# A change to a kernel

A Trainium2 kernel in raw Bass. Each change is traced through the code before it is run; then its result is given, and at the end why.

## The inputs

The reference program's inputs, by name, type and shape:

~~~text
x: float32 [1, 128, 128]
ctx_768: float32 [1, 2048, 96]
mask_BxS2_bk0: bool [1, 2048]
mask_BxS2_bf1: bool [1, 2048]
L0_xattn_Wq: float32 [128, 1024]
L0_xattn_Wk: float32 [96, 1024]
L0_xattn_Wv: float32 [96, 1024]
L0_xattn_Wo: float32 [1024, 128]
L0_xattn_bo: float32 [128]
L0_attn_Wa_w: float32 [32, 128]
L0_attn_Wa_b: float32 [32]
L0_attn_B_w: float32 [32, 128]
L0_attn_C_w: float32 [128, 32]
L0_attn_D_w: float32 [128, 128]
L0_ffn_gate_w: float32 [128, 8]
L0_ffn_gate_b: float32 [8]
L0_ffn_w1: float32 [8, 128, 512]
L0_ffn_b1: float32 [8, 512]
L0_ffn_w2: float32 [8, 512, 128]
L0_ffn_b2: float32 [8, 128]
L1_xattn_Wq: float32 [128, 128]
L1_xattn_bq: float32 [128]
L1_xattn_Wk: float32 [96, 128]
L1_xattn_bk: float32 [128]
L1_xattn_Wv: float32 [96, 128]
L1_xattn_bv: float32 [128]
L1_xattn_Wo: float32 [128, 128]
L1_xattn_bo: float32 [128]
L1_attn_in_proj_w: float32 [512, 128]
L1_attn_conv_w: float32 [256, 4]
L1_attn_conv_b: float32 [256]
L1_attn_x_proj_w: float32 [33, 256]
L1_attn_A_log: float32 [256, 16]
L1_attn_D_param: float32 [256]
L1_attn_dt_w: float32 [256, 1]
L1_attn_dt_b: float32 [256]
L1_attn_out_w: float32 [128, 256]
L1_attn_ln_g: float32 [256]
L1_attn_ln_b: float32 [256]
L1_ffn_gate_w: float32 [64, 128]
L1_ffn_gate_bias: float32 [64]
L1_ffn_eg_w: float32 [64, 64, 128]
L1_ffn_eu_w: float32 [64, 64, 128]
L1_ffn_ed_w: float32 [64, 128, 64]
L1_ffn_sg_w: float32 [128, 128]
L1_ffn_su_w: float32 [128, 128]
L1_ffn_sd_w: float32 [128, 128]
L2_xattn_ln_x_g: float32 [96]
L2_xattn_ln_x_b: float32 [96]
L2_xattn_ln_l_g: float32 [128]
L2_xattn_ln_l_b: float32 [128]
L2_xattn_qn_g: float32 [64]
L2_xattn_kn_g: float32 [64]
L2_xattn_Wq: float32 [128, 128]
L2_xattn_Wkv: float32 [256, 96]
L2_xattn_Wlkv: float32 [256, 128]
L2_xattn_Wo: float32 [128, 128]
L2_xattn_bo: float32 [128]
L2_attn_Wq: float32 [128, 128]
L2_attn_bq: float32 [128]
L2_attn_Wk: float32 [128, 128]
L2_attn_bk: float32 [128]
L2_attn_Wv: float32 [128, 128]
L2_attn_bv: float32 [128]
L2_attn_Wo: float32 [128, 128]
L2_attn_bo: float32 [128]
L2_ffn_router_w: float32 [32, 128]
L2_ffn_expert_weights: float32 [32, 128, 128]
L3_xattn_Wq: float32 [128, 128]
L3_xattn_Wk: float32 [96, 128]
L3_xattn_Wv: float32 [96, 128]
L3_xattn_Wo: float32 [128, 128]
L3_attn_Wq: float32 [128, 128]
L3_attn_Wk: float32 [128, 128]
L3_attn_Wv: float32 [128, 128]
L3_ffn_kernel: bfloat16 [128, 128]
L3_ffn_input_scale: float32 [1]
L3_ffn_kernel_scale: float32 [1]
L3_ffn_bias: bfloat16 [128]
~~~

## The kernel

This version passes the check below. Parts that the changes do not touch are left out, as marked.

~~~python
from contextlib import ExitStack
import concourse.bass as bass
from concourse import mybir
F32 = mybir.dt.float32
F32R = mybir.dt.float32r
BF16 = mybir.dt.bfloat16
FP8 = mybir.dt.float8e4
U8 = mybir.dt.uint8
ALU = mybir.AluOpType
ACT = mybir.ActivationFunctionType
AX = mybir.AxisListType
T = 128
D = 128
C = 96
S = 2048
NC = S // 128
H = 16
# ... lines 18 to 35 left out
SPEC_CTX = [("wk1", C, D), ("wv1", C, D), ("bk1", D, 1)]
# ... lines 37 to 47 left out
SPEC_L3 = [("wq", D, D), ("wk", C, D), ("wv", C, D), ("wo", D, D), ("sqT", D, D), ("skT", D, D), ("svT", D, D)]
def perceiver(nc, a, out):
    ctx = ExitStack()
    with ctx:
        sems = {}
        def sem(name):
            if name not in sems:
                sems[name] = ctx.enter_context(nc.semaphore(name))
            return sems[name]
        def sb(name, shape, dt=F32):
            return ctx.enter_context(nc.sbuf_tensor(name, shape, dt))
        lay = {}
        for key, spec in (("ctx", SPEC_CTX), ("x0", SPEC_X0), ("l0", SPEC_L0), ("l1", SPEC_L1),
# ... lines 61 to 66 left out
        ctxT = sb("ctxT", [128, S])
        ctx1 = sb("ctx1", [128, NC, C + 1])
        qs = sb("qs", [128, H * T], BF16)
        with nc.sbuf_tensor("ctxR", [C, S], F32R) as ctxR, nc.sbuf_tensor("qkR", [C, H * T], F32R) as qkR:
            pass
        v3 = sb("v3", [128, NC, D])
        v1 = sb("v1", [128, NC, D])
        packs = {k: sb("pack_" + k, [128, lay[k][1]]) for k in ("ctx", "l0", "l1", "l2", "l3")}
        def w(key, name, rows=None):
            r, at, cols = lay[key][0][name]
            t = r32 if key == "x0" else packs[key]
            return t[0:r, at:at + cols]
# ... lines 79 to 89 left out
        m8 = sb("m8", [128, H])
        m4 = sb("m4", [128, 4])
# ... lines 92 to 101 left out
        nclamp = sb("nclamp", [128, 1])
# ... lines 103 to 128 left out
        ps = ctx.enter_context(nc.psum_tensor("ps", [128, 4096], F32))
        def bank(i, n=1):
            return ps[:, 512 * i:512 * (i + n)]
# ... lines 132 to 134 left out
        block = ctx.enter_context(nc.Block())
        chain = {"dve": 0, "act": 0, "pool": 0}
        def dve_then(ins):
            chain["dve"] += 1
            ins.then_inc(sem("dve_step"), 1)
            nc.vector.wait_ge(sem("dve_step"), chain["dve"])
# ... lines 141 to 144 left out
        def pool_then(ins):
            chain["pool"] += 1
            ins.then_inc(sem("pool_step"), 1)
            nc.gpsimd.wait_ge(sem("pool_step"), chain["pool"])
        V, A, PE, G = nc.vector, nc.scalar, nc.tensor, nc.gpsimd
# ... lines 150 to 163 left out
        def norm_act(k):
            A.wait_ge(sem("ln_stats"), k + 1)
            act_then(A.activation(lnv[:, :], mv[:, 1:2], ACT.Ln, bias=eps[:, :]))
            A.activation(rstd[:, :], lnv[:, :], ACT.Exp, scale=-0.5).then_inc(sem("ln_rstd"), 1)
        def norm_pe(k):
            PE.wait_ge(sem("ln_xn"), k + 1)
            PE.transpose(bank(7)[:, 0:128], xn[:, :], ident[:, :]).then_inc(sem("ln_t"), 1)
            PE.wait_ge(sem("ln_xnT"), turned(k))
        def top_k(n, k, dst):
            width = n + 8 - k
            dve_then(V.memset(lw[:, n:width], SENT))
            dve_then(V.max(top[:, :], lw[:, 0:width]))
            dve_then(V.memset(top2[:, :], SENT))
            dve_then(V.tensor_copy(top2[:, 0:k], top[:, 0:k]))
            dve_then(V.match_replace(lr[:, 0:width], top2[:, :], lw[:, 0:width], TAKEN))
            dve_then(V.tensor_tensor(dst, lr[:, 0:n], lw[:, 0:n], ALU.not_equal))
        def split_dve(src, t1, t2, part):
            dve_then(V.tensor_copy(part(0), src))
            dve_then(V.tensor_tensor(t1, src, part(0), ALU.subtract))
            dve_then(V.tensor_copy(part(1), t1))
            dve_then(V.tensor_tensor(t2, t1, part(1), ALU.subtract))
# ... lines 185 to 191 stand in the diff
            res = t[:, 2048:4096]
            parts = t[:, 4096:7168].bitcast(BF16).rearrange("p (i s) -> p i s", i=3)
            return kt, res, parts
# ... lines 195 to 203 stand in the diff
                mm = PE.matmul(ps[:, 512 * first + 128 * i:512 * first + 128 * i + 128],
                               ctxT[0:C, 128 * c:128 * c + 128], wv, start=True, stop=True)
            mm.then_inc(sem("v_mm"), 1)
        V3_PARTS = (range(12, NC), range(0, 12))
        def values3_act(part, first):
            A.wait_ge(sem("v_mm"), 2 + part)
# ... lines 210 to 220 stand in the diff
            pool_then(G.tensor_copy(parts[:, 0, :], kt))
            pool_then(G.tensor_tensor(res, kt, parts[:, 0, :], ALU.subtract))
            pool_then(G.tensor_copy(parts[:, 1, :], res))
            pool_then(G.tensor_tensor(kt, res, parts[:, 1, :], ALU.subtract))
            G.tensor_copy(parts[:, 2, :], kt).then_inc(sem("k_parts"), 1)
        def stack_keys_sync(n):
            _, _, parts = kv_views(n)
            sy = nc.sync
            sy.wait_ge(sem("k_parts"), n + 1)
            sy.dma_start(k_scr[n].rearrange("i p s -> p i s"), parts).then_inc(sem("d_kscr"), 16)
            sy.wait_ge(sem("d_kscr"), 16 * (n + 1))
            for r in range(9):
                src = k_scr[n, r % 3].rearrange("(h d) s -> d h s", h=H)
                if n == 1 and r == 0:
                    sy.wait_ge(sem("x2_done"), 1)
                sy.dma_start(KS[SHIFT + HD * r:SHIFT + HD * (r + 1), :, :], src).then_inc(sem("d_ks"), 16)
        def stack_queries_pe(n, j):
            PE.wait_ge(sem("q_parts"), n + 1)
            rows = slice(32 * j, 32 * j + 32)
            for hh in range(QH):
                for i in range(3):
                    at = 2 * 3 * HD - 3 * HD * i
                    mm = PE.matmul(bank(j)[0:KROWS, 128 * hh:128 * hh + 128], qsel[rows, hh, at:at + KROWS],
                                   qpart[rows, i, :], start=(i == 0), stop=(i == 2), tile_position=(32 * j, 0))
            mm.then_inc(sem("q_stack"), 1)
        def stack_queries_act(n):
            for j in range(4):
                A.wait_ge(sem("q_stack"), 4 * n + j + 1)
                A.activation(qs[0:KROWS, 512 * j:512 * j + 512], bank(j)[0:KROWS, :], ACT.Copy)\
                    .then_inc(sem("qs"), 1)
        def selection_dve():
            dve_then(V.tensor_reduce(sel32[:, :], identb[:, :].rearrange("p (g n) -> p n g", g=4)[:, 0:16, :],
                                     AX.X, ALU.max))
            dve_then(V.memset(qsel[:, :, :], 0.0))
            for r in range(3):
                at = SHIFT + 2 * 3 * HD + HD * r
                dve_then(V.tensor_reduce(qsel[:, :, at:at + HD],
                                         identb[:, :].rearrange("p (g j d) -> p j d g", g=4, j=QH), AX.X, ALU.max))
        NA, NB = 32, 64
        PBUFS = 4
# ... lines 261 to 266 stand in the diff
                PE.wait_ge(sem("at_max"), NA * k + a - 1)
            if a % 8 == 0 and a:
                PE.wait_ge(sem("at_shift"), 4 * k + a // 8)
                if k == 1:
                    PE.wait_ge(sem("at_clipE"), a // 8)
            rows = KROWS + (k == 2)
            for j in range(2):
                key = 1024 * half + 512 * j
                out_ = bank(4 + 2 * (a % 2) + j)
                if k == 0:
                    mm = PE.matmul(out_, qkR[:, 128 * h:128 * h + 128], ctxR[:, key:key + 512], start=True, stop=True)
                else:
                    mm = PE.matmul(out_, QS[0:rows, h, :], KS[0:rows, h, key:key + 512], start=True, stop=True)
            mm.then_inc(sem("at_a"), 1)
        def shift_pe(k, g):
            PE.wait_ge(sem("at_neg"), 4 * k + g + 1)
            if k == 0:
                PE.transpose(bank(4)[0:C + H, 0:128], nmx[:, :], ident[:, :]).then_inc(sem("at_negT"), 1)
            else:
                PE.transpose(bank(4).bitcast(BF16)[0:SHIFT, 0:128], npart[:, :, :].rearrange("p i h -> p (i h)"),
                             identb[:, :]).then_inc(sem("at_negT"), 1)
        def clip_bound_pe(g):
            PE.wait_ge(sem("at_shift"), 4 + g + 1)
            PE.matmul(bank(5), KS[0:SHIFT, 0, 0:128], qs[0:SHIFT, 512 * g:512 * g + 512], start=True, stop=True)\
                .then_inc(sem("at_clipM"), 1)
        def scores_pe(k, b):
            g, c = b // NC, b % NC
# ... lines 294 to 303 stand in the diff
            else:
                rows = KROWS + (k == 2)
                for hh in range(QH):
                    h = QH * g + hh
                    mm = PE.matmul(bank(2 + b % 2)[:, 128 * hh:128 * hh + 128],
                                   KS[0:rows, h, 128 * c:128 * c + 128], QS[0:rows, h, :], start=True, stop=True)
# ... lines 310 to 316 stand in the diff
            if k == 0:
                for hh in range(QH):
                    mm = PE.matmul(acc[:, 97 * hh:97 * hh + 97], p[:, 128 * hh:128 * hh + 128], ctx1[:, c, :],
                                   start=(c == 0 and hh == 0), stop=(c == NC - 1), skip_group_check=True)
            else:
                v = v1 if k == 1 else v3
                for t in range(4):
                    mm = PE.matmul(acc[32 * t:32 * t + 32, 0:256],
                                   v[:, c, 32 * g:32 * g + 32] if t < 2 else ones[:, 0:32],
                                   p[:, 256 * (t % 2):256 * (t % 2) + 256], start=(c == 0), stop=(c == NC - 1),
                                   tile_position=(0, 32 * t), skip_group_check=True)
            mm.then_inc(sem("at_pv"), 1)
        def core_pe(k, extra):
            for a in range(8):
                if k and a % 2 == 0:
                    stack_queries_pe(k - 1, a // 2)
# ... lines 333 to 338 stand in the diff
            if k == 1:
                clip_bound_pe(0)
            scores_pe(k, 0)
            scores_pe(k, 1)
            for b in range(NB):
                g, c = b // NC, b % NC
                if b + 2 < NB:
                    scores_pe(k, b + 2)
                if c == 0 and g == 0 and k == 1:
                    PE.wait_ge(sem("v_ev"), 1)
                if c == 0 and g == 0 and k == 2:
                    PE.wait_ge(sem("v_ev"), 3)
                if g < 3 and c < 8:
                    max_unit_pe(k, 8 * (g + 1) + c)
                products_pe(k, b)
                if g < 3 and c == 9:
                    shift_pe(k, g + 1)
                if g < 3 and c == 11 and k == 1:
                    clip_bound_pe(g + 1)
                extra(g, c)
# ... lines 359 to 381 stand in the diff
                V.tensor_reduce(pm[:, a:a + 1], bank(4 + 2 * (a % 2), 2), AX.X, ALU.max, negate=True)\
                    .then_inc(sem("at_max"), 1)
            def negated(g):
                V.wait_ge(sem("at_max"), NA * k + 8 * (g + 1))
                pairs = pm[:, 8 * g:8 * g + 8].rearrange("p (h i) -> p h i", i=2)
                q = slice(QH * g, QH * g + QH)
                if k == 0:
                    V.tensor_reduce(nmx[:, C + QH * g:C + QH * g + QH], pairs, AX.X, ALU.min)\
                        .then_inc(sem("at_neg"), 1)
                    return
                dve_then(V.tensor_reduce(nm[:, q], pairs, AX.X, ALU.min))
                if k == 1:
                    dve_then(V.tensor_scalar(nm[:, q], nm[:, q], CLAMP, -CLAMP, ALU.min, ALU.max))
                split_dve(nm[:, q], r1[:, 0:QH], r2[:, 0:QH], lambda i: npart[:, i, q])
                V.tensor_copy(npart[:, 2, q], r2[:, 0:QH]).then_inc(sem("at_neg"), 1)
            def shift(g):
                V.wait_ge(sem("at_negT"), 4 * k + g + 1)
                lo, n = (C, H) if k == 0 else (0, SHIFT)
                src = bank(4) if k == 0 else bank(4).bitcast(BF16)
                dst = QK[:, 512 * g:512 * g + 512].rearrange("p (h q) -> p h q", h=QH) if k == 0 \
                    else QS[:, QH * g:QH * g + QH, :]
                V.tensor_tensor(dst[lo:lo + n, :, :],
# ... lines 404 to 418 stand in the diff
                if k == 0:
                    o = acc[:, 0:388].rearrange("p (h c) -> p h c", h=QH)
                    dve_then(V.reciprocal(rec[:, QH * g:QH * g + QH], o[:, :, C]))
                    V.tensor_tensor(o0[:, QH * g:QH * g + QH, :], o[:, :, 0:C],
                                    rec[:, QH * g:QH * g + QH].unsqueeze(2).to_broadcast([128, QH, C]), ALU.mult)\
                        .then_inc(sem("at_o"), 1)
                    return
                gr = slice(32 * g, 32 * g + 32)
                for t in range(4):
                    dst = num if t < 2 else den
                    i = V.tensor_tensor(dst[gr, 256 * (t % 2):256 * (t % 2) + 256].rearrange("p (j q) -> p j q", j=2),
                                        acc[32 * t:32 * t + 32, 0:256].rearrange("p (j q) -> p j q", j=2),
                                        m4[gr, 2 * (t % 2):2 * (t % 2) + 2].unsqueeze(2).to_broadcast([32, 2, 128]),
                                        ALU.mult)
                i.then_inc(sem("at_o"), 1)
            for a in range(8):
                reduce_max(a)
# ... lines 436 to 446 stand in the diff
                    negated(g + 1)
                if g < 3 and c == 10:
                    shift(g + 1)
                if c == 4 and g:
                    results(g - 1)
                extra(g, c)
            results(3)
        def nothing(g, c):
            pass
        def narrow_pe(n):
            key = "l1" if n == 0 else "l3"
            PE.matmul(bank(4)[:, 0:128], w(key, "wq"), xnT[:, :], start=True, stop=True)\
                .then_inc(sem("nq_mm"), 1)
            PE.wait_ge(sem("d_ks"), 16 * 9 * (n + 1))
            PE.wait_ge(sem("ks_ones"), n + 1)
            if n == 1:
                PE.wait_ge(sem("d_mask3"), 32)
            core_pe(n + 1, nothing)
            PE.wait_ge(sem("n_att"), n + 1)
            mm = PE.matmul(bank(2)[:, 0:128], attT[:, :], w(key, "wo"), start=True, stop=(n == 1))
            if n == 0:
                mm = PE.matmul(bank(2)[:, 0:128], ones[0:1, :], w(key, "bo"), start=False, stop=True)
            mm.then_inc(sem("n_out"), 1)
        def narrow_act(n):
            stack_queries_act(n)
            core_act(n + 1)
        def narrow_dve(n):
# ... lines 474 to 483 left out
            dve_then(V.tensor_reduce(r1[:, :], den.rearrange("p (j q) -> p q j", j=4), AX.X, ALU.add))
            dve_then(V.reciprocal(r1[:, :], r1[:, :]))
            dve_then(V.tensor_reduce(att[:, :], num.rearrange("p (j q) -> p q j", j=4), AX.X, ALU.add))
# ... lines 487 to 514 left out
            for h in range(QH * g, QH * g + QH):
                mm = PE.matmul(bank(x0_bank_W[g])[0:DH0, 128 * (h % 4):128 * (h % 4) + 128], wv0[:, h, :],
                               oT[:, h, :], start=True, stop=True)
            mm.then_inc(sem("x0_vT"), 1)
        def x0_out_pe(g):
            PE.wait_ge(sem("x0_vTe"), g + 1)
            if g == 0:
                PE.wait_ge(sem("x0_oTe"), 3)
            for h in range(QH * g, QH * g + QH):
                PE.matmul(bank(6)[:, 0:128], vT[:, h, :], wo0[:, h, :], start=(h == 0), stop=False,
                          skip_group_check=True)
        def x0_extra_pe(g, c):
            if g == 3 and c in (1, 3, 5):
                x0_turn_pe((c - 1) // 2)
            if g == 3 and c in (7, 9, 11):
                x0_values_pe((c - 7) // 2)
            if g == 3 and c in (13, 14, 15):
                x0_out_pe(c - 13)
        def x0_pe():
            PE.wait_ge(sem("d_x0"), 16)
            for h in range(H):
                mm = PE.matmul(bank(h // 4)[0:DH0, 128 * (h % 4):128 * (h % 4) + 128],
# ... lines 537 to 543 stand in the diff
                    PE.wait_ge(sem("x0_qe"), h // 4 + 1)
                mm = PE.matmul(bank(4 + h // 4)[0:C, 128 * (h % 4):128 * (h % 4) + 128], wkT[:, h, :],
                               q0T[:, 128 * h:128 * h + 128], start=True, stop=True)
                if h % 4 == 3:
                    mm.then_inc(sem("x0_qk"), 1)
            PE.wait_ge(sem("x0_qkR"), 4)
            PE.wait_ge(sem("ctxR"), 1)
            PE.wait_ge(sem("d_ctx1"), 16)
            core_pe(0, x0_extra_pe)
            x0_turn_pe(3)
            x0_values_pe(3)
            x0_out_pe(3)
            PE.matmul(bank(6)[:, 0:128], ones[0:1, :], w("x0", "bo"), start=False, stop=True,
                      skip_group_check=True).then_inc(sem("x0_out"), 1)
        def x0_act():
            for g in range(4):
# ... lines 560 to 565 stand in the diff
                fp8_weights_dve()
            if g == 3 and c in (6, 8, 10):
                x0_turn_dve((c - 6) // 2)
            if g == 3 and c in (11, 13, 15):
                x0_values_dve((c - 11) // 2)
        def x0_turn_dve(g):
            V.wait_ge(sem("x0_oT"), g + 1)
            V.tensor_copy(oT[:, 4 * g:4 * g + 4, :].rearrange("p h q -> p (h q)"), bank(x0_bank_T[g])[0:C, :])\
                .then_inc(sem("x0_oTe"), 1)
        def x0_values_dve(g):
            V.wait_ge(sem("x0_vT"), g + 1)
            V.tensor_copy(vT[:, 4 * g:4 * g + 4, :].rearrange("p h q -> p (h q)"), bank(x0_bank_W[g])[0:DH0, :])\
                .then_inc(sem("x0_vTe"), 1)
        def x0_dve():
            for g in range(4):
                V.wait_ge(sem("x0_q"), g + 1)
                V.tensor_scalar(q0T[:, 512 * g:512 * g + 512], bank(g)[0:DH0, :], DH0 ** -0.5, None, ALU.mult)\
                    .then_inc(sem("x0_qe"), 1)
            for g in range(4):
                V.wait_ge(sem("x0_qact"), g + 1)
                V.tensor_copy(qkR[:, 512 * g:512 * g + 512], bank(4 + g)[0:C, :]).then_inc(sem("x0_qkR"), 1)
            core_dve(0, x0_extra_dve)
            x0_turn_dve(3)
            x0_values_dve(3)
            V.wait_ge(sem("x0_out"), 1)
            dve_then(V.tensor_tensor(x[:, :], bank(6)[:, 0:128], x[:, :], ALU.add))
        sc = {"a": pbuf[0:32, 1, 0:T], "h": pbuf[0:32, 1, T:2 * T]}
        nwab = sb("nwab", [32, 1])
        def rec_pe():
            PE.wait_ge(sem("d_l0"), 16)
            PE.matmul(bank(0)[0:32, 0:128], w("l0", "waT"), xnT[:, :], start=True, stop=True)\
                .then_inc(sem("rec_mm"), 1)
            PE.matmul(bank(1)[0:32, 0:128], w("l0", "bT"), xnT[:, :], start=True, stop=True)\
                .then_inc(sem("rec_mm"), 1)
            values_pe(0, 3)
            PE.wait_ge(sem("rec_h"), 1)
            PE.matmul(bank(2)[:, 0:128], sc["h"][:, :], w("l0", "cT"), start=True, stop=False)
            PE.matmul(bank(2)[:, 0:128], xnT[:, :], w("l0", "dT"), start=False, stop=True)\
                .then_inc(sem("rec_mm"), 1)
        def rec_act():
            A.wait_ge(sem("rec_mm"), 1)
            A.wait_ge(sem("rec_nb"), 1)
            A.activation(sc["a"][:, :], bank(0)[0:32, 0:128], ACT.Exp, bias=nwab[:, :], scale=-1.0)\
                .then_inc(sem("rec_e"), 1)
            A.wait_ge(sem("v_mm"), 1)
            A.activation(v1[:, :, :].rearrange("p c d -> p (c d)"), bank(3, 4), ACT.Copy).then_inc(sem("v_ev"), 1)
# ... lines 612 to 657 left out
        def moe0_act():
            for e in range(8):
# ... lines 660 to 662 left out
                for c in range(4):
                    i = A.activation(hid[e % 2][:, 128 * c:128 * c + 128], bank(e % 2)[:, 128 * c:128 * c + 128],
                                     ACT.Relu, bias=w("l0", "b1")[:, 4 * e + c:4 * e + c + 1])
# ... lines 666 to 732 left out
        def sigmoid(dst, src, signal):
            act_then(A.activation(dst, src, ACT.Exp, scale=-1.0))
            act_then(A.activation(dst, dst, ACT.Ln, bias=one[:, :]))
            A.activation(dst, dst, ACT.Exp, scale=-1.0).then_inc(signal, 1)
        def mamba_act():
            A.wait_ge(sem("mb_mm"), 1)
            A.wait_ge(sem("mb_xin"), 1)
            A.activation(negA[:, :], w("l1", "alog"), ACT.Exp).then_inc(sem("mb_negA"), 1)
# ... lines 741 to 744 left out
            act_then(A.activation(t2, t1, ACT.Exp))
            A.activation(t2, t2, ACT.Ln, bias=one[:, :]).then_inc(sem("mb_act"), 1)
            A.wait_ge(sem("mb_conv"), 3)
            for c in range(2):
                for n in range(16):
                    i = A.activation(dA[:, c, n, :], c2(dt_)[:, c, :], ACT.Exp,
# ... lines 751 to 753 left out
            act_then(A.activation(r1[:, :], bank(1)[:, 0:128], ACT.Ln, bias=eps[:, :]))
            A.activation(r1[:, :], r1[:, :], ACT.Exp, scale=-0.5).then_inc(sem("mb_act"), 1)
        def mamba_dve():
# ... lines 757 to 799 left out
            for c in range(2):
# ... lines 801 to 808 left out
                dve_then(V.tensor_reduce(c2(y_)[:, c, :], hs[:, c, :, :].rearrange("p n t -> p t n"), AX.X, ALU.add))
# ... lines 810 to 864 left out
        def moe1_act():
            A.wait_ge(sem("m1_gate"), 1)
            A.activation(lr[:, 0:64], bank(6)[:, 128:192], ACT.Exp, scale=-1.0).then_inc(sem("m1_sig"), 1)
# ... lines 868 to 875 left out
        def moe1_dve():
# ... lines 877 to 881 left out
            dve_then(V.tensor_reduce(lw[:, 0:8], sm[:, :].rearrange("p (g e) -> p g e", g=8), AX.X, ALU.max))
# ... lines 883 to 889 left out
            dve_then(V.tensor_reduce(sc1[:, :], sm[:, :], AX.X, ALU.add))
# ... lines 891 to 935 left out
        def context_stats_pe(u):
            if u < CJ:
# ... lines 938 to 941 left out
                PE.matmul(bank(4)[0:C, :], c96[0:C, :], ctxT[0:C, chunk(u)], start=True, stop=True)\
# ... lines 943 to 975 left out
        def context_act(u):
# ... lines 977 to 980 left out
            if 0 <= j < CJ:
                A.wait_ge(sem("xa_var"), j + 1)
                act_then(A.activation(aux[0:C, chunk(j)], bank(5)[0:C, :], ACT.Ln, bias=eps[0:C, :]))
                A.activation(aux[0:C, chunk(j)], aux[0:C, chunk(j)], ACT.Exp, scale=-0.5)\
# ... lines 985 to 992 left out
            if 0 <= j < CJ:
                A.wait_ge(sem("xa_clamped"), j + 1)
                act_then(A.activation(aux[:, chunk(j)], aux[:, chunk(j)], ACT.Ln))
                A.activation(aux[:, chunk(j)], aux[:, chunk(j)], ACT.Exp, scale=-0.5)\
                    .then_inc(sem("xa_key_rstd"), 1)
        def context_first_dve(u):
# ... lines 999 to 1003 left out
            if u < CJ:
                V.wait_ge(sem("xa_mean"), u + 1)
                V.tensor_tensor(xcn[:, chunk(u)], ctxT[0:C, chunk(u)], bank(4)[0:C, :], ALU.subtract)\
# ... lines 1007 to 1046 left out
        def x2_pe():
            keys_pe(1, (0, 1))
            PE.wait_ge(sem("x2_dve"), 1)
            PE.transpose(bank(4)[:, 0:128], att[:, :], ident[:, :]).then_inc(sem("x2_mm"), 1)
            keys_pe(1, (2,))
# ... lines 1052 to 1056 left out
            keys_pe(1, (3,))
# ... lines 1058 to 1061 left out
            PE.wait_ge(sem("k_ev"), 2)
# ... lines 1063 to 1086 left out
        def x2_act():
            A.wait_ge(sem("x2_ls"), 1)
            act_then(A.activation(lnv[:, :], mv[:, 1:2], ACT.Ln, bias=eps[:, :]))
            A.activation(rstd[:, :], lnv[:, :], ACT.Exp, scale=-0.5).then_inc(sem("x2_r"), 1)
# ... lines 1091 to 1094 left out
            A.activation(aux[:, S:KQ], aux[:, S:KQ], ACT.Exp, scale=-0.5).then_inc(sem("x2_r"), 1)
            values3_act(0, 7)
            values3_act(1, 5)
            for h in range(2):
                A.wait_ge(sem("x2_m"), h + 1)
                for j in range(SJ):
                    n = min(512, KL - 512 * j)
                    if h == 1:
                        A.wait_ge(sem("x2_t"), j + 1)
                    A.activation(pp[:, chunk(j, n)], bank(j)[:, 0:n], ACT.Exp, bias=nm[:, h:h + 1],
                                 accum_out=sums[:, SJ * h + j:SJ * h + j + 1]).then_inc(sem("x2_exp"), 1)
        def x2_dve():
            dve_then(V.bn_stats(st[:, :], xn[:, :]))
            V.bn_aggr(mv[:, :], st[:, :]).then_inc(sem("x2_ls"), 1)
            V.wait_ge(sem("x2_r"), 1)
            V.wait_ge(sem("x2_ls"), 1)
            V.tensor_scalar(att[:, :], xn[:, :], mv[:, 0:1], rstd[:, :], ALU.subtract, ALU.mult)\
                .then_inc(sem("x2_dve"), 1)
            V.wait_ge(sem("x2_mm"), 1)
            V.tensor_scalar(lnT, bank(4)[:, 0:128], w("l2", "llg"), w("l2", "llb"), ALU.mult, ALU.add)\
                .then_inc(sem("x2_dve"), 1)
            V.wait_ge(sem("x2_mm"), 2)
# ... lines 1117 to 1123 stand in the diff
            V.wait_ge(sem("x2_r"), 2)
            dve_then(V.scalar_tensor_tensor(kq2[:, S:KL], kq2[:, S:KL], w("l2", "kng"), aux[:, S:KL],
                                            ALU.mult, ALU.mult))
            dve_then(V.scalar_tensor_tensor(kq2[:, KL:KQ], kq2[:, KL:KQ], w("l2", "qng"), aux[:, KL:KQ],
                                            ALU.mult, ALU.mult))
            for h in range(2):
                dve_then(V.tensor_scalar(qm[:, h, :], kq2[:, KL:KQ], mh[:, h:h + 1], 64 ** -0.5,
                                         ALU.mult, ALU.mult))
            V.sem_inc(sem("x2_dve"), 1)
            V.tensor_scalar(mrow3, mask3u[0:1, :], -1.0, BIG, ALU.add, ALU.mult).then_inc(sem("mrow3"), 1)
            def largest(h):
                V.wait_ge(sem("x2_s"), h + 1)
                V.tensor_reduce(nm[:, h:h + 1], ps[:, 0:KL], AX.X, ALU.max, negate=True).then_inc(sem("x2_m"), 1)
            largest(0)
            for h in range(2):
                for i in range(SJ):
                    V.wait_ge(sem("x2_t"), SJ * h + i + 1)
                    if h == 1 and i == 0:
                        V.wait_ge(sem("x2_mm"), 4)
                    n = min(4, 17 - 4 * i)
                    V.tensor_copy(ppT[:, 4 * i:4 * i + n, :].rearrange("p c q -> p (c q)"),
# ... lines 1145 to 1149 left out
                dve_then(V.tensor_reduce(sc1[:, :], sums[:, SJ * h:SJ * h + SJ], AX.X, ALU.add))
# ... lines 1151 to 1179 left out
        def lin_act():
            A.wait_ge(sem("li_dve"), 1)
            A.activation(fe[:, 0:128], fe[:, 0:128], ACT.Exp).then_inc(sem("li_act"), 1)
            A.wait_ge(sem("li_dve"), 2)
            A.activation(fe[:, 128:256], fe[:, 128:256], ACT.Exp).then_inc(sem("li_act"), 1)
        def lin_dve():
# ... lines 1186 to 1198 left out
            dve_then(V.tensor_tensor(kvm[:, 0:128].rearrange("p (h d) -> p h d", h=H),
                                     bank(3)[:, 0:128].rearrange("p (h d) -> p h d", h=H),
                                     m8[:, :].unsqueeze(2).to_broadcast([128, H, HD]), ALU.mult))
            dve_then(V.tensor_copy(sc1[:, :], bank(3)[:, 128:129]))
            V.tensor_scalar(kvm[:, 128:144], m8[:, :], sc1[:, :], None, ALU.mult).then_inc(sem("li_dve"), 1)
# ... lines 1204 to 1224 left out
        def moe2_act():
            A.wait_ge(sem("m2_s"), 1)
            A.activation(sm[:, 0:32], bank(7)[:, 128:160], ACT.Exp, bias=nm[:, 0:1], accum_out=sc1[:, :])\
                .then_inc(sem("m2_e"), 1)
        def moe2_dve():
            V.wait_ge(sem("m2_gate"), 1)
            V.tensor_reduce(nm[:, 0:1], bank(7)[:, 128:160], AX.X, ALU.max, negate=True).then_inc(sem("m2_s"), 1)
# ... lines 1232 to 1277 left out
        def self_act():
            for g in range(4):
                A.wait_ge(sem("sa_less"), g + 1)
                A.activation(s3[:, chunk(g)], s3[:, chunk(g)], ACT.Exp).then_inc(sem("sa_exp"), 1)
# ... lines 1282 to 1286 left out
        def self_dve():
# ... lines 1288 to 1291 left out
            def own_keys(g):
                V.tensor_tensor(heads(kbd[:, chunk(g)]), bank(1)[:, 0:128].unsqueeze(1).to_broadcast([128, QH, 128]),
                                m8[:, QH * g:QH * g + QH].unsqueeze(2).to_broadcast([128, QH, 128]), ALU.mult)\
                    .then_inc(sem("sa_k"), 1)
            def less_maxima(g):
                V.wait_ge(sem("sa_s"), g + 1)
                q = slice(QH * g, QH * g + QH)
                dve_then(V.tensor_reduce(nm[:, q], heads(bank(4 + g)), AX.X, ALU.max))
# ... lines 1300 to 1365 left out
        def _(sy):
            load(sy, x[:, :], a["x"], "x")
            load(sy, ctxT[0:C, :], a["ctxT"], "ctxT")
            load(sy, packs["ctx"][:, :], a["pack_ctx"], "ctx")
            load(sy, r32[:, 0:H * DH0], a["pack_x0"][:, 0:H * DH0], "x0")
            load(sy, r32[:, H * DH0:lay["x0"][1]], a["pack_x0"][:, H * DH0:], "x0r")
            load(sy, ctx1[:, :, 0:C], a["ctx"].rearrange("(c p) n -> p c n", p=128), "ctx1")
# ... lines 1373 to 1391 left out
            load(sy, mrow8, a["mask2"], "m8")
# ... lines 1393 to 1402 left out
        def _(g):
            pool_then(G.memset(ident[:, :], 0.0))
            pool_then(G.affine_select(out=ident[:, :], in_=ident[:, :], compare_op=ALU.not_equal, fill=1.0,
                                      base=0, pattern=[[-1, 128]], channel_multiplier=1))
            pool_then(G.memset(one[:, :], 1.0))
            pool_then(G.memset(eps[:, :], EPS))
            G.sem_inc(sem("consts"), 1)
            pool_then(G.memset(identb[:, :], 0.0))
            pool_then(G.affine_select(out=identb[:, :], in_=identb[:, :], compare_op=ALU.not_equal, fill=1.0,
                                      base=0, pattern=[[-1, 128]], channel_multiplier=1))
            pool_then(G.memset(ones[:, :], 1.0))
            pool_then(G.memset(c96[:, :], 1.0 / C))
            pool_then(G.memset(c256[:, :], 1.0 / 256))
            pool_then(G.memset(ctx1[:, :, C:C + 1], 1.0))
            pool_then(G.memset(ctxT[C:128, :], 1.0))
            pool_then(G.memset(nmx[:, :], 0.0))
            pool_then(G.memset(nclamp[:, :], -CLAMP))
            pool_then(G.memset(npart[:, :, :], 0.0))
            pool_then(G.memset(m16[:, :], 0.0))
            for b in (0, 16, 32, 96):
                pool_then(G.affine_select(out=m16[:, :], in_=m16[:, :], compare_op=ALU.not_equal, fill=1.0,
                                          base=-b, pattern=[[-1, H]], channel_multiplier=1))
            for t, wd, n, v, inner in ((m8, HD, H, 1.0, 1), (mh, 64, 2, 1.0, 1), (half64, 64, 2, 1.0 / 64, 64)):
                pool_then(G.memset(t[:, :], v))
                view = t[:, :].rearrange("p (h i) -> p h i", h=n)
                pool_then(G.affine_select(out=view, in_=view, compare_op=ALU.is_ge, fill=0.0, base=0,
                                          pattern=[[-wd, n], [0, inner]], channel_multiplier=1))
                pool_then(G.affine_select(out=view, in_=view, compare_op=ALU.is_ge, fill=0.0, base=wd - 1,
                                          pattern=[[wd, n], [0, inner]], channel_multiplier=-1))
            G.sem_inc(sem("consts"), 1)
# ... lines 1433 to 1438 stand in the diff
                pool_then(G.tensor_copy(bc_w[:, k, :, :, 0:16],
                                        c2(w("l1", "xpT"))[:, :, 1 + 16 * k:17 + 16 * k].unsqueeze(2)
                                        .to_broadcast([128, 2, 3, 16])))
            G.sem_inc(sem("mb_w"), 1)
            G.wait_ge(sem("d_m8"), 16)
            pool_then(G.memset(mrow[:, S:KL], 0.0))
            pool_then(G.tensor_scalar(mrow[:, 0:S], mrow8, -1.0, BIG, ALU.add, ALU.mult))
            G.sem_inc(sem("x2_mask"), 1)
            split_keys_pool(1)
            G.wait_ge(sem("x2_done"), 1)
            pool_then(G.memset(ks_region[0:SHIFT, :], TWO_ONES))
            G.sem_inc(sem("ks_ones"), 1)
        @block.scalar
        def _(act):
            A.preload_act_table_set("natural_log_exp_and_others")
# ... lines 1454 to 1460 stand in the diff
            rec_act()
            norm_act(2)
            moe0_act()
            norm_act(3)
            narrow_act(0)
            norm_act(4)
            mamba_act()
            norm_act(5)
            moe1_act()
            norm_act(6)
            x2_act()
            norm_act(7)
            lin_act()
            norm_act(8)
            moe2_act()
            norm_act(9)
            narrow_act(1)
            norm_act(10)
            self_act()
            norm_act(11)
        @block.vector
        def _(dve):
            V.wait_ge(sem("consts"), 1)
            V.wait_ge(sem("d_x"), 16)
            norm_dve(0)
            V.wait_ge(sem("consts"), 2)
            dve_then(V.tensor_reduce(m4[:, :], m8[:, :].rearrange("p (g j) -> p j g", g=4), AX.X, ALU.add))
            selection_dve()
            V.wait_ge(sem("d_ctxT"), 16)
            V.tensor_copy(ctxR[:, :], ctxT[0:C, :]).then_inc(sem("ctxR"), 1)
            x0_dve()
            V.sem_inc(sem("x0_done"), 1)
            norm_dve(1)
            rec_dve()
            norm_dve(2)
            moe0_dve()
            norm_dve(3)
            V.wait_ge(sem("d_l1"), 16)
            narrow_dve(0)
            norm_dve(4)
            mamba_dve()
            V.sem_inc(sem("mamba_done"), 1)
            norm_dve(5)
            V.wait_ge(sem("d_l2"), 16)
            moe1_dve()
            V.sem_inc(sem("moe1_done"), 1)
            norm_dve(6)
            x2_dve()
            V.sem_inc(sem("x2_done"), 1)
            norm_dve(7)
            lin_dve()
            norm_dve(8)
            moe2_dve()
            norm_dve(9)
            narrow_dve(1)
            norm_dve(10)
            self_dve()
            norm_dve(11)
            fp8_dve()
        @block.tensor
        def _(pe):
            PE.wait_ge(sem("consts"), 1)
# ... lines 1523 to 1529 stand in the diff
            rec_pe()
            norm_pe(2)
            moe0_pe()
            norm_pe(3)
            PE.wait_ge(sem("d_l1"), 16)
            narrow_pe(0)
            norm_pe(4)
            mamba_pe()
            norm_pe(5)
            PE.wait_ge(sem("d_l2"), 16)
            moe1_pe()
            PE.wait_ge(sem("d_l3"), 16)
            PE.wait_ge(sem("moe1_done"), 1)
            x2_pe()
            norm_pe(7)
            lin_pe()
            norm_pe(8)
            moe2_pe()
            norm_pe(9)
            narrow_pe(1)
            norm_pe(10)
            self_pe()
            norm_pe(11)
            fp8_pe()
def _packed(np, spec, parts):
    at = sum(cols for _, _, cols in spec)
# ... lines 1556 to 1561 left out
def kernel(**inputs):
# ... lines 1563 to 1570 left out
    ar = {
        "x": i["x"].reshape(T, D),
        "ctx": i["ctx_768"].reshape(S, C),
        "ctxT": i["ctx_768"].reshape(S, C).T,
        "pack_ctx": _packed(np, SPEC_CTX, {
            "wk1": i["L1_xattn_Wk"], "wv1": i["L1_xattn_Wv"], "bk1": i["L1_xattn_bk"]}),
# ... lines 1577 to 1607 left out
        "pack_l3": _packed(np, SPEC_L3, {
            "wq": i["L3_xattn_Wq"], "wk": i["L3_xattn_Wk"], "wv": i["L3_xattn_Wv"], "wo": i["L3_xattn_Wo"],
# ... lines 1610 to 1634 left out
~~~

## The check

Each version is built for the chip and then run in the instruction-level simulator with its race detector on. The run must end, and the outputs must be finite and agree with the reference within bounds. A version can fail by a data race, a semaphore race, a deadlock, NaN or inf, wrong values, a read of memory that it has not written, or a refusal by the build. The simulator fills memory that was never written with NaN and refuses most reads of bytes that still belong to an earlier tile.

## Change 1, to the kernel above

~~~diff
--- before.py
+++ after.py
@@ -185,7 +185,6 @@
         def load(eng, dst, src, group):
             eng.dma_start(dst, src).then_inc(sem("d_" + group), 16)
         kreg = [w32, r32]
-        kb = [4, 0]
         def kv_views(n):
             t = kreg[n]
             kt = t[:, 0:2048]
@@ -195,9 +194,8 @@
         def keys_pe(n, chunks=range(4)):
             wk = w("ctx", "wk1") if n == 0 else w("l3", "wk")
             for j in chunks:
-                mm = PE.matmul(bank(kb[n] + j), wk, ctxT[0:C, 512 * j:512 * j + 512], start=True, stop=True)
-            if 3 in chunks:
-                mm.then_inc(sem("k_mm"), 1)
+                PE.matmul(bank(j), wk, ctxT[0:C, 512 * j:512 * j + 512], start=True, stop=True)\
+                    .then_inc(sem("k_mm"), 1)
         def values_pe(n, first, chunks=range(NC)):
             wv = w("ctx", "wv1") if n == 0 else w("l3", "wv")
             for i, c in enumerate(chunks):
@@ -210,11 +208,12 @@
             c = V3_PARTS[part]
             A.activation(v3[:, c[0]:c[-1] + 1, :].rearrange("p c d -> p (c d)"),
                          ps[:, 512 * first:512 * first + 128 * len(c)], ACT.Copy).then_inc(sem("v_ev"), 1)
-        def keys_act(n):
-            kt, _, _ = kv_views(n)
-            A.wait_ge(sem("k_mm"), n + 1)
-            if n == 0:
-                A.activation(kt, bank(4, 4), ACT.Identity, bias=w("ctx", "bk1")).then_inc(sem("k_ev"), 1)
+        def keys_act():
+            kt, _, _ = kv_views(0)
+            for j in range(4):
+                A.wait_ge(sem("k_mm"), j + 1)
+                i = A.activation(kt[:, 512 * j:512 * j + 512], bank(j), ACT.Identity, bias=w("ctx", "bk1"))
+            i.then_inc(sem("k_ev"), 1)
         def split_keys_pool(n):
             kt, res, parts = kv_views(n)
             G.wait_ge(sem("k_ev"), n + 1)
@@ -261,6 +260,21 @@
         P = [scr[:, 512 * i:512 * i + 512] for i in range(PBUFS)]
         num, den = scr[:, 2048:2560], scr[:, 2560:3072]
         E = v3[:, :, :].rearrange("p c d -> p (c d)")
+        def by_pool(b):
+            return b // NC < 3 and b % NC < 8 and b % 2 == 1
+        def clips(b):
+            return sum(by_pool(i) == by_pool(b) for i in range(b + 1))
+        def lower_bound(b):
+            return E[:, 512 * (b // NC):512 * (b // NC) + 512]
+        def clip_pool():
+            for b in range(NB):
+                if by_pool(b):
+                    if b % NC == 1:
+                        G.wait_ge(sem("at_clipE"), b // NC + 1)
+                    G.wait_ge(sem("at_exp"), NB + b + 1)
+                    p = P[b % PBUFS]
+                    pool_then(G.tensor_scalar(p, p, 1.0, None, ALU.min))
+                    G.tensor_tensor(p, p, lower_bound(b), ALU.max).then_inc(sem("at_clip_pool"), 1)
         def max_unit_pe(k, a):
             h, half = a // 2, a % 2
             if a >= 2:
@@ -294,10 +308,7 @@
             if c == 0:
                 PE.wait_ge(sem("at_shift"), 4 * k + g + 1)
             if b >= 2:
-                if k == 1:
-                    PE.wait_ge(sem("at_clip"), b - 1)
-                else:
-                    PE.wait_ge(sem("at_exp"), NB * k + b - 1)
+                PE.wait_ge(sem("at_exp"), NB * k + b - 1)
             if k == 0:
                 mm = PE.matmul(bank(2 + b % 2), ctxT[0:C + H, 128 * c:128 * c + 128],
                                QK[0:C + H, 512 * g:512 * g + 512], start=True, stop=True)
@@ -310,7 +321,10 @@
             mm.then_inc(sem("at_k"), 1)
         def products_pe(k, b):
             g, c = b // NC, b % NC
-            PE.wait_ge(sem("at_exp"), NB * k + b + 1)
+            if k == 1:
+                PE.wait_ge(sem("at_clip_pool" if by_pool(b) else "at_clip"), clips(b))
+            else:
+                PE.wait_ge(sem("at_exp"), NB * k + b + 1)
             if c == 0 and g >= 2:
                 PE.wait_ge(sem("at_o"), 4 * k + g - 1)
             p, acc = P[b % PBUFS], bank(g % 2)
@@ -333,6 +347,10 @@
                 if k and a == 0:
                     PE.wait_ge(sem("qs"), 4 * (k - 1) + 1)
                 max_unit_pe(k, a)
+                if k == 0 and a % 2 == 1:
+                    keys_pe(0, (a // 2,))
+            if k == 0:
+                PE.wait_ge(sem("k_ev"), 1)
             if k:
                 PE.wait_ge(sem("qs"), 4 * k)
             shift_pe(k, 0)
@@ -359,23 +377,19 @@
         def core_act(k):
             def clip_bound(g):
                 A.wait_ge(sem("at_clipM"), g + 1)
-                A.activation(E[:, 512 * g:512 * g + 512], bank(5), ACT.Identity, bias=nclamp[:, :])\
+                A.activation(E[:, 512 * g:512 * g + 512], bank(5), ACT.Exp, bias=nclamp[:, :])\
                     .then_inc(sem("at_clipE"), 1)
             if k == 1:
                 clip_bound(0)
             for b in range(NB):
                 g, c = b // NC, b % NC
                 p = P[b % PBUFS]
-                if k == 1:
-                    A.wait_ge(sem("at_clip"), b + 1)
-                    A.activation(p, p, ACT.Exp).then_inc(sem("at_exp"), 1)
-                    if g < 3 and c == 12:
-                        clip_bound(g + 1)
-                else:
-                    A.wait_ge(sem("at_k"), NB * k + b + 1)
-                    if b >= PBUFS:
-                        A.wait_ge(sem("at_pv"), NB * k + b - PBUFS + 1)
-                    A.activation(p, bank(2 + b % 2), ACT.Exp).then_inc(sem("at_exp"), 1)
+                A.wait_ge(sem("at_k"), NB * k + b + 1)
+                if b >= PBUFS:
+                    A.wait_ge(sem("at_pv"), NB * k + b - PBUFS + 1)
+                A.activation(p, bank(2 + b % 2), ACT.Exp).then_inc(sem("at_exp"), 1)
+                if k == 1 and g < 3 and c == 12:
+                    clip_bound(g + 1)
         def core_dve(k, extra):
             def reduce_max(a):
                 V.wait_ge(sem("at_a"), NA * k + a + 1)
@@ -404,15 +418,14 @@
                                 src[lo:lo + n, 0:128].unsqueeze(1).to_broadcast([n, QH, 128]),
                                 m16[lo:lo + n, QH * g:QH * g + QH].unsqueeze(2).to_broadcast([n, QH, 128]),
                                 ALU.mult).then_inc(sem("at_shift"), 1)
-            def clip(b):
-                V.wait_ge(sem("at_k"), NB * k + b + 1)
-                if b >= PBUFS:
-                    V.wait_ge(sem("at_pv"), NB * k + b - PBUFS + 1)
+            def clip_dve(b):
+                if by_pool(b):
+                    return
+                V.wait_ge(sem("at_exp"), NB * k + b + 1)
                 if b % NC == 0:
                     V.wait_ge(sem("at_clipE"), b // NC + 1)
-                V.scalar_tensor_tensor(P[b % PBUFS], bank(2 + b % 2), 0.0,
-                                       E[:, 512 * (b // NC):512 * (b // NC) + 512], ALU.min, ALU.max)\
-                    .then_inc(sem("at_clip"), 1)
+                p = P[b % PBUFS]
+                V.scalar_tensor_tensor(p, p, 1.0, lower_bound(b), ALU.min, ALU.max).then_inc(sem("at_clip"), 1)
             def results(g):
                 V.wait_ge(sem("at_pv"), NB * k + NC * (g + 1))
                 acc = bank(g % 2)
@@ -436,11 +449,11 @@
             negated(0)
             shift(0)
             if k == 1:
-                clip(0)
+                clip_dve(0)
             for b in range(NB):
                 g, c = b // NC, b % NC
                 if k == 1 and b + 1 < NB:
-                    clip(b + 1)
+                    clip_dve(b + 1)
                 if g < 3 and c < 8:
                     reduce_max(8 * (g + 1) + c)
                 if g < 3 and c == 8:
@@ -537,7 +550,6 @@
                                w("x0", "wq")[:, DH0 * h:DH0 * h + DH0], xnT[:, :], start=True, stop=True)
                 if h % 4 == 3:
                     mm.then_inc(sem("x0_q"), 1)
-            PE.wait_ge(sem("k_ev"), 1)
             PE.wait_ge(sem("d_x0r"), 16)
             for h in range(H):
                 if h % 4 == 0:
@@ -560,6 +572,7 @@
                 A.wait_ge(sem("x0_qk"), g + 1)
                 A.activation(QK[0:C, 512 * g:512 * g + 512], bank(4 + g)[0:C, :], ACT.Copy)\
                     .then_inc(sem("x0_qact"), 1)
+            keys_act()
             core_act(0)
         def x0_extra_dve(g, c):
             if g == 1 and c == 12:
@@ -1117,7 +1130,7 @@
             V.tensor_copy(kq2[:, S:KQ], bank(4)[:, 128:384]).then_inc(sem("x2_lat"), 1)
             dve_then(V.tensor_copy(vv[:, 16, :], bank(4)[:, 384:512]))
             V.wait_ge(sem("d_m3"), 16)
-            V.wait_ge(sem("k_mm"), 2)
+            V.wait_ge(sem("k_mm"), 8)
             V.tensor_tensor(kv_views(1)[0], bank(0, 4), mask3u, ALU.mult).then_inc(sem("k_ev"), 1)
             V.wait_ge(sem("x2_mm"), 3)
             V.tensor_scalar(aux[:, S:KQ], bank(5)[:, 0:256], 1e-16, None, ALU.max).then_inc(sem("x2_lat"), 1)
@@ -1433,6 +1446,7 @@
             pool_then(G.memset(ks_region[0:SHIFT, :], TWO_ONES))
             G.sem_inc(sem("ks_ones"), 1)
             split_keys_pool(0)
+            clip_pool()
             G.wait_ge(sem("n_att"), 1)
             pool_then(G.memset(KR[:, 12416:12800], 0.0))
             for k in range(2):
@@ -1454,7 +1468,6 @@
             A.wait_ge(sem("consts"), 1)
             norm_act(0)
             A.wait_ge(sem("d_ctx"), 16)
-            keys_act(0)
             A.wait_ge(sem("consts"), 2)
             x0_act()
             norm_act(1)
@@ -1523,7 +1536,6 @@
             norm_pe(0)
             PE.wait_ge(sem("d_ctx"), 16)
             PE.wait_ge(sem("d_ctxT"), 16)
-            keys_pe(0)
             PE.wait_ge(sem("consts"), 2)
             x0_pe()
             norm_pe(1)
~~~

### Trace

1. Hunks in order.
 - `kb` goes, so `keys_pe` uses `bank(j)` and increments `k_mm` once per chunk.
 - `keys_act` becomes four ACT reads of banks 0 to 3 into `kt`, with `k_ev` on the last.
 - `by_pool`, `clips`, `lower_bound` and `clip_pool` appear, with semaphore `at_clip_pool`.
 - `scores_pe` waits on `at_exp` for every k, and `products_pe` waits on `at_clip` or `at_clip_pool` when k is 1.
 - `core_pe` issues key chunks after odd `a` for k=0, then waits for `k_ev`.
 - `core_act` writes exp(scores) to `P` directly, and E becomes an exponential.
 - `clip_dve` works in place on `P` and skips Pool's blocks.
 - The `k_ev` wait leaves `x0_pe`; `keys_act()` moves into `x0_act`, right before `core_act(0)`; x2's `k_mm` wait becomes 8.
 - Pool calls `clip_pool()` after `split_keys_pool(0)`, and the early key calls on ACT and PE go.

2. Are banks 0 to 3 free when the moved keys arrive? The q0 matmuls used `bank(h // 4)`. PE then waits `x0_qe` 1, 2, 3, 4, so DVE's reads of banks 0 to 3 are done before `core_pe(0)`. Max units write `bank(4 + 2 * (a % 2) + j)`, which is banks 4 to 7. Chunks 0 to 3 go after a=1, 3, 5, 7, one bank each. ACT reads bank 0 after `k_mm` 1 while PE writes bank 1, so the banks stay distinct. The next writers are scores in banks 2 and 3 and products in banks 0 and 1; both follow `PE.wait_ge(sem("k_ev"), 1)`. The increment sits on the fourth activation only, and the Trainium skill's PSUM page states that ScalarE's queue is strict FIFO, so the earlier three reads are covered.

3. Can that wait close a circle? ACT reaches `keys_act` after four `x0_qact` increments, and DVE's `x0_qkR` needs those, so ACT is there before PE leaves its own `x0_qkR` wait. DVE performs `reduce_max` for a=0 to 7 without needing keys. PE's a=2 needs `at_max` 1, and a=7 needs 6. ACT needs nothing beyond `k_mm` 1 to 4. No circle. Operands: `d_ctx` and `d_ctxT` are still waited for on PE, and `d_ctx` on ACT for `bk1`.

4. `k_mm` totals: four from n=0, and in x2 the calls `(0, 1)`, `(2,)`, `(3,)` add four. DVE's wait of 8 therefore means all four x2 chunks, and it reads `bank(0, 4)`, the same banks n=1 had under `kb[1] = 0`. `k_ev` remains one per n.

5. Does the later key split starve anything? Pool has already signalled `consts` twice and `ks_ones`. The sync loads for `ctx1` and both x0 packs precede in the printed order. The consumer in `narrow_pe(0)` waits `d_ks` 144. `kt` is in `w32`; other users of `w32` in that span are not printed, but the old code's Pool split also ran after x0 had begun.

6. Counts for the clip. Pool takes c=1, 3, 5, 7 in g=0, 1, 2: 12 blocks; DVE takes 52. Trips: `clips(0)` is 1 on DVE; `clips(1)` is 1 on Pool; `clips(2)` is 2 on DVE; `clips(17)` is 5 on Pool; `clips(63)` is 52 on DVE. Each block increments its own semaphore once, in block order on a single engine, and both semaphores start at zero because only k=1 uses them. A wait cannot be met by the other engine's increment.

7. Who touches P and the score banks, and when? For b=5: ACT waits `at_k` 70 and `at_pv` 66, so products of block 1 have read P[1], and those had waited for Pool's clip of block 1. ACT writes P[1]; Pool waits `at_exp` 70, then does min, and `pool_then` orders it before max; PE waits `at_clip_pool` 3, which is `clips(5)`. Scores of block 7 write bank 3 after `at_exp` 70, meaning block 5's exp has read that bank. Block 63 waits `at_pv` 124, which is block 59's product. Everything is ordered through semaphores. At b=0 to 3 ACT has no `at_pv` wait, but `at_k` 65 follows PE's wait for DVE's `ln_xnT` and the earlier core's results. The opening of `narrow_dve` is not printed.

8. E and bank 5: ACT writes E's group g columns with `at_clipE` g+1. DVE waits for it at b%16=0 and Pool at c=1; DVE's later blocks follow on its queue. E is `v3`, which shares bytes with the released `ctxR`/`qkR` region; those were read only in core 0, and x2's values come after `n_att`. Bank 5 is rewritten by max units only after `at_clipE`.

9. Could ACT's stop at c=12 deadlock? ACT finishes exp 12, then needs `at_clipM` g+2. PE issues that bound after products of c=11, which need DVE's clip of c=11, done at DVE iteration 10 before `shift(g + 1)`. That shift needs `at_negT`, issued by PE after products of c=9, whose clip was DVE iteration 8; `negated` follows in that same iteration. PE's scores of c=13 need only exp 11. The chain completes, and DVE's clip of c=13 then waits for exp 13, which ACT reaches afterwards. For g=0 the first bound precedes all scores. DVE's `clip_dve(0)` needs exp 0, which needs only that bound and scores 0.

10. Are the new operations legal? Pool's `tensor_scalar` and `tensor_tensor` see only `scr` and E, both in SBUF, so the rule against PSUM on GpSimd holds. DVE's form reads SBUF with all operands starting at partition 0. Exp is in the preloaded `natural_log_exp_and_others` set. One new semaphore is added; the total cannot be formed.

11. Are the values the same? Old: exp(max(min(s, 0), L)). New: max(min(exp(s), 1), exp(L)). Exp is monotone, so they agree to table precision. Could exp(s) overflow? The shift is the row maximum limited to ±CLAMP, so s exceeds 0 only when the row maximum passes CLAMP, and an overflow needs an excess near 88. CLAMP's value is not printed. exp(L) can become small but not NaN.

12. Forecast: no fault follows from the printed lines. The riskiest new access is Pool's in-place clip of `P`, closed by `at_exp` before it, `at_clip_pool` before PE, and `at_pv` before ACT's next write. What remains is unseen aliasing of `scr` or `w32`, and overflow of raw scores. A pass is expected.

Verdict before the run: it passes the check (chance of passing: 80 in 100).

### Result

The version was refused by the build.

~~~text
AssertionError: tensor_tensor on nc.gpsimd: max with in0 dt.float32, in1 dt.float32 and out dt.float32 has no Pool-engine datapath: with a floating-point out the Pool engine runs only pow, or add, subtract and mult on floating-point inputs (neuron-cc: NCC_IBIR766 "the Pool engine only supports pow/add/subtract/mult for float TensorTensor", or NCC_IXCG966 / NCC_IXCG083 when in0 is a 32- or 64-bit integer); use nc.vector.tensor_tensor
  line 1644, in kernel: perceiver(nc, aps, res)
  line 1415, in perceiver: @block.gpsimd
  line 1449, in _: clip_pool()
  line 277, in clip_pool: G.tensor_tensor(p, p, lower_bound(b), ALU.max).then_inc(sem("at_clip_pool"), 1)
~~~

## Trying a fix

The message refuses `G.tensor_tensor(p, p, lower_bound(b), ALU.max)` in `clip_pool`, line 277, because Pool runs a floating-point `tensor_tensor` only with pow, add, subtract or mult, and here both inputs and the output are float32. Step 10 checked the memory spaces and missed the operation. The change added this line. The `tensor_scalar` with `ALU.min` before it had already been accepted when line 277 was reached. A repair must keep Pool's 12 blocks and give the same maximum. `lower_bound(b)` varies along the free dimension, so it cannot become a pointer scalar. With L for the bound, max(p, L) equals L + max(p - L, 0): a Pool subtract, a maximum against the constant 0 and an add. Moving the blocks to DVE would undo the split. The other printed Pool `tensor_tensor` calls are subtractions.

~~~diff
--- before.py
+++ after.py
@@ -275,5 +275,7 @@
                     p = P[b % PBUFS]
                     pool_then(G.tensor_scalar(p, p, 1.0, None, ALU.min))
-                    G.tensor_tensor(p, p, lower_bound(b), ALU.max).then_inc(sem("at_clip_pool"), 1)
+                    pool_then(G.tensor_tensor(p, p, lower_bound(b), ALU.subtract))
+                    pool_then(G.tensor_scalar(p, p, 0.0, None, ALU.max))
+                    G.tensor_tensor(p, p, lower_bound(b), ALU.add).then_inc(sem("at_clip_pool"), 1)
         def max_unit_pe(k, a):
             h, half = a // 2, a % 2
~~~

Both `tensor_tensor` calls now use permitted operations, and `pool_then` orders each in-place step. `at_clip_pool` still rises once per block, on the add, so `clips(b)` keeps its counts. Values at or below the bound return exactly the bound; others gain two roundings no coarser than float32 at their size. The minimum with 1 comes first, so an infinity cannot reach the subtraction. Remaining risks are Pool's `tensor_scalar` maximum and any fault the refusal hid, likely in unprinted uses of `w32`. Chance of passing: 80 in 100.

The patched version passed the check.

The run confirms that the build takes the three-instruction form and that order and values hold in the simulator; the patched version was not run on a chip. The patch cures the fault for the check. Pool keeps its 12 blocks, at the price of two more Pool instructions in each, 24 in all, and of added float32 rounding for values above the bound. The printed code shows no other place to mend.

## Why change 1 failed

The rule that decides the case comes from the message: with a floating-point output, Pool's `tensor_tensor` runs only pow, add, subtract and mult. The first block that `by_pool` selects, b=1, already raises the assertion while `clip_pool()` is being traced, so no semaphore value or schedule enters into it. Before the change, DVE did this clipping, and Pool's printed `tensor_tensor` calls, in `split_keys_pool`, only subtracted.

On a chip. The build refuses this version, so no program exists and nothing reaches a chip.

The trace in hindsight. Step 10 went wrong. It asked "Are the new operations legal?" and answered for Pool with "see only `scr` and E, both in SBUF, so the rule against PSUM on GpSimd holds". That tests where the operands live; the operation and dtype were never examined. The printed code gives `ALU.max` on a tensor-tensor call, and `v3` is float32 by the default of `sb` (the declaration of `scr` is not printed; the message gives float32), so a reader who knows the message's list could have refused it at sight. The Trainium skill's GPSIMD page names elementwise max as work for VectorE, but on grounds of speed, so that entry does not settle legality.

The counts in step 6 hold on recount: 12 Pool blocks, 52 DVE blocks, `clips(17)` 5. Step 12's list of remaining risks, aliasing and overflow, missed the instruction that decides the case. The patched version passed with the change's semaphores and waits untouched, so the refusal hid no second fault that the check could see.

To carry over. When a change moves elementwise work to Pool, check each instruction's ALU operation and dtypes against what that engine accepts for that instruction, not only the memory of its operands: a `tensor_tensor` there with a floating-point output is limited to pow, or to add, subtract and mult on floating-point inputs.
